# A change to a kernel

A Trainium2 kernel in raw Bass. Each change is traced through the code before it is run; then its result is given, and at the end why.

## The inputs

From the reference program:

~~~python
kernel_name = 'mk_recurrent_d2_jaxref_r8_6fe09d'
~~~

The reference program's inputs, by name, type and shape:

~~~text
L0_attn_x: float32 [2, 512, 256]
L0_attn_norm_scale: float32 [256]
L0_attn_in_proj_w: float32 [256, 1284]
L0_attn_conv_weight: float32 [4, 512]
L0_attn_conv_bias: float32 [512]
L0_attn_A_log: float32 [4]
L0_attn_dt_bias: float32 [4]
L0_attn_D: float32 [512]
L0_attn_out_proj_w: float32 [512, 256]
L0_ffn_gate_w: float32 [8, 256]
L0_ffn_fc1_w: float32 [8, 704, 256]
L0_ffn_fc2_w: float32 [8, 704, 256]
L0_ffn_proj_w: float32 [8, 256, 704]
L1_attn_Wq: float32 [2048, 256]
L1_attn_Wk: float32 [512, 256]
L1_attn_Wv: float32 [512, 256]
L1_attn_Wo: float32 [256, 2048]
L1_ffn_gamma: float32 [256]
L1_ffn_beta: float32 [256]
L1_ffn_weight: float32 [256, 256]
L1_ffn_bias: float32 [256]
L1_ffn_alpha: float32 [256]
~~~

## The kernel

This version passes the check below. Parts that the changes do not touch are left out, as marked.

~~~python
import concourse.bass as bass
from concourse import mybir
from contextlib import ExitStack
F32 = mybir.dt.float32
F32R = mybir.dt.float32r
BF16 = mybir.dt.bfloat16
U32 = mybir.dt.uint32
I32 = mybir.dt.int32
P = 128
BATCH, SEQ, C = 2, 512, 256
T = BATCH * SEQ
NT = T // P
TB = SEQ // P
KC = C // P
HALF = SEQ
DI, NH = 512, 4
NCH = DI // P
PROJ = 2 * DI + NH + 2 * P
DT0 = 2 * DI
B0, C0 = DT0 + NH, DT0 + NH + P
TAPS = 4
E, I = 8, 704
FULL = I // P
TAIL = I - FULL * P
NTAIL = E * TAIL // P
WM = 3 * C
FC2, PJ = C, 2 * C
H, KVH, HD = 32, 8, 64
GQ = H // KVH
GW = GQ * HD + 2 * HD
NR = GQ + 1
PAIRS = BATCH * GQ // 2
NCOL = P * TB * (TB + 1) // 2
PARAMS = {}
# ... lines 35 to 39 left out
NPARAM = _at
NCONST = 3 * P + E
NCOMB = E + NTAIL
NJ = 2 * T // P + E - 1
SLOTS = NJ * P
HC = FULL + 1
MASKED = -1e30
PROJS = [("ssm", m) for m in range(NCH)] + [("B", 0), ("C", 0)] + [("gate", m) for m in range(NCH)]
POFF = [P * j * (j + 1) // 2 for j in range(TB)]
SCORES = [[(0, 3, 0)], [(0, 2, 0), (0, 0, 3 * P)], [(0, 1, 0), (1, 1, 2 * P)], [(1, 3, 0)], [(1, 2, 0), (1, 0, 3 * P)]]
MASKS = [(3 * P, 3 * P), (2 * P, 2 * P), (P, 0), (3 * P, 3 * P), (2 * P, 2 * P)]
HEADS_AT = (3, 5)
TURNED = [[(0, 0, 0)], [(0, 1, 0), (0, 3, 3 * P)], [(1, 0, 0)], [(1, 1, 0), (1, 3, 3 * P)], [(0, 2, 0), (1, 2, 2 * P)]]
STEPS = 5 * PAIRS
LAG = 6
TO_V = 2
def schedule(kind):
    own = [(14, 0, "VO", 0, 0), (1, 8, "Kh", 1, 0), (2, 6, "Kl", 1, 0)]
    for r in range(PAIRS):
        for k in range(5):
            n = 5 * r + k
            own += [(n, 2, "S", r, k), (n, 4, "E", r, k), (n + LAG, 3, "T", r, k), (n + LAG + TO_V, 5, "A", r, k)]
        for h in range(2):
            own += [(5 * r + HEADS_AT[h], 5, "N", r, h)]
        own += [(5 * r + 4 + LAG + TO_V + 1, 1, "O", r, 0)]
    for b in range(BATCH):
        if kind != "first":
            own += [(10 * b + 2, 8, "Vh", b, 0), (10 * b + 3, 8, "Vl", b, 0)]
        for m in range(KC):
            own += [(10 * b + 9 + LAG + TO_V + 3 + m, 8.5, "W", b * KC + m, 0)]
    def half(i, n, slow):
        z = [(n, 8, "Q", i, 0), (n + 1, 8, "Q", i, 1), (n + 1, 8, "r", i, 0), (n + 2, 8, "r", i, 1), (n + 3, 6, "a", i, 0),
             (n + 4, 6, "a", i, 1), (n + 5, 8, "h", i, 0)]
        return z + [(n + 6, 6, "l", i, 0), (n + 6 + slow, 6, "l", i, 1)]
    ready = [(11, 8, "Kh", 2, 0), (12, 6, "Kl", 2, 0)]
    if kind == "first":
        ready += [(0, 7, "KW", 0, 0), (3, 0, "VQ", 0, 0)] + half(1, 0, 1) + half(2, 7, 0) + half(3, 13, 0)
        for b in range(BATCH):
            n = 3 + 7 * b
            for k in range(2):
                ready += [(n + k, 8.2, "Kq", b, k), (n + k + 1, 8.2, "Kr", b, k), (n + k + 4, 6.2, "Ka", b, k)]
        ready += [(1 + t, 8.95, "F", t, 0) for t in range(NT)]
        for k in range(KC * BATCH):
            ready += [(16 + k // 2, 8.4, "G", k, 0)]
    else:
        ready += [(0, 1, "VQ", 0, 0)] + half(2, 3, 0) + half(3, 13, 0)
    ends = [(4 + 2 * n, 8.6, "Z", n, 0) for n in range(KC * BATCH)]
    lists = {"first": [(own, False), (ready, False)], "middle": [(own, True), (own, False), (ready, False)],
             "last": [(own, True), (own, False)], "tail": [(own, True), (ends, False)]}[kind]
    picked = [(n - late * STEPS, p, late, op, i, k) for at, late in lists for n, p, op, i, k in at if (n >= STEPS) == late]
    return [z[2:] for z in sorted(picked, key=lambda z: z[:2])]
Q_MOVES = 4 * 16 * GQ
def q_moved(b, groups):
    return groups * Q_MOVES - (Q_MOVES // 2 if b == 0 else 0)
K_MOVES = 4 * 16
def layered_kernel(nc, x, params, consts, select, rope, w_in, w_out, w_moe, w_moe_tail, w_qkv, w_o, w_sign, out):
    ALU = mybir.AluOpType
    ACT = mybir.ActivationFunctionType
    AX = mybir.AxisListType
    ctx = ExitStack()
    with ctx:
        def sem(name):
            return ctx.enter_context(nc.semaphore(name))
        def sb(name, shape, dt=F32, scope=ctx):
            return scope.enter_context(nc.sbuf_tensor(name, shape, dt))
        bank = [ctx.enter_context(nc.psum_tensor(f"bank{i}", [P, HALF], F32)) for i in range(8)]
        cst = sb("cst", [P, NCONST])
        ident, upto, after = cst[:, 0:P], cst[:, P:2 * P], cst[:, 2 * P:3 * P]
# ... lines 108 to 126 left out
        def col(name, i=0):
            return par[:, PARAMS[name][0] + i:PARAMS[name][0] + i + 1]
        def cols(name):
            return par[:, PARAMS[name][0]:PARAMS[name][0] + PARAMS[name][1]]
# ... lines 131 to 168 left out
        BT = sb("BT", [P, T], F32, s1)
        CT = sb("CT", [P, T], F32, s1)
# ... lines 171 to 232 left out
        v_all = sb("v_all", [P, NT, KVH * HD], F32, s3)
        v_exp = sb("v_exp", [P, NT, HD], F32, s3)
        v_hi = sb("v_hi", [P, NT, 3 * HD], F32R, s3)
# ... lines 236 to 243 left out
        def k_mix(r, b):
            if r == 0:
                return prob[:, b, :, :].rearrange("p h n -> p (h n)")[:, 0:4 * HALF].rearrange("p (i j n) -> p i j n", i=2, j=2)
            return v_all[:, b * TB:(b + 1) * TB, :].rearrange("p (i j) n -> p i j n", i=2)
        s3.close()
        x_sorted = nc.dram_tensor("x_sorted", (SLOTS, C), F32, kind="Internal").ap()
        slot_row = nc.dram_tensor("slot_row", (SLOTS, 2), U32, kind="Internal").ap()
        y_rows = nc.dram_tensor("y_rows", (2 * T + SLOTS, C), F32, kind="Internal").ap()
        k_rows = nc.dram_tensor("k_rows", (KVH, HD // 2, 2, T), F32, kind="Internal").ap()
        v_rows = nc.dram_tensor("v_rows", (T, KVH * HD), F32, kind="Internal").ap()
        def sems(names):
            return (sem(n) for n in names.split())
# ... lines 256 to 287 left out
        v_full, v_copied, kx_full, kx_roped, kadd_done, k_in, khi_done, klo_done, vhi_done, vlo_done = sems(
            "v_full v_copied kx_full kx_roped kadd_done k_in khi_done klo_done vhi_done vlo_done")
# ... lines 290 to 301 left out
        def end_phase(eng):
            k = ends[eng.engine] = ends.get(eng.engine, 0) + 1
            eng.drain().then_inc(phase_done, 1)
            eng.wait_ge(phase_done, 5 * k)
        def stepper(eng, signal):
            n = [0]
            def then(ins):
                n[0] += 1
                ins.then_inc(signal, 1)
                eng.wait_ge(signal, n[0])
            return then
        vec = nc.vector
        TT, TS, STT = vec.tensor_tensor, vec.tensor_scalar, vec.scalar_tensor_tensor
# ... lines 315 to 317 left out
        def carried(c):
            return c - c // TB
        @block.sync
        def _(sp):
# ... lines 322 to 328 left out
            def load_wk(r, c, s, to):
                at = GQ * HD + s * HD // 2
                sp.dma_start(to.rearrange("p (g d) -> p g d", g=GQ),
                             w_qkv[r * GQ:(r + 1) * GQ, :, c, at:at + HD // 2].rearrange("g p d -> p g d")).then_inc(kv_in, 16)
# ... lines 333 to 351 left out
            def expert_rows(j):
                s = j % 3
                e = sp.value_load(owner[0:1, j:j + 1], min_val=0, max_val=E - 1)
                if j > 2:
                    sp.wait_ge(hid_full, 3 * j - 6)
                sp.dma_start(wm[:, s, :, 0:PJ], wv[bass.ds(e, 1), :, :, 0:PJ].rearrange("a i p n -> p (a i) n")).then_inc(expert_in[s], 16)
                for f in range(2):
                    sp.dma_start(wtl[:, s, :, f * TAIL:(f + 1) * TAIL],
                                 tails[bass.ds(e // 2, 1), bass.ds(e % 2, 1), :, 2 * f:2 * f + 2, :].rearrange(
                                     "a b p k q -> (a b p) k q")).then_inc(expert_in[s], 16)
            def expert_back(j):
                s = j % 3
                e = sp.value_load(owner[0:1, j:j + 1], min_val=0, max_val=E - 1)
                if j > 2:
                    sp.wait_ge(row_full, j - 2)
                sp.dma_start(wm[:, s, :, PJ:WM], wv[bass.ds(e, 1), :, :, PJ:WM].rearrange("a i p n -> p (a i) n")).then_inc(back_in[s], 16)
                sp.dma_start(ptl[TAIL:P, s, :], tail_rows[bass.ds(e // 2, 1), bass.ds(e % 2, 1), :, PJ:WM].rearrange(
                    "a b q n -> (a b q) n")).then_inc(back_in[s], 16)
# ... lines 370 to 376 left out
            sp.dma_start(xg[:, 4:NJ, :], xr[:, 4:NJ, :]).then_inc(xg_in[2], 16)
            with nc.allow_non_contiguous_dma(reason="one index and one weight per row"):
                sp.dma_start(to_row[:, :, :], slot_row.rearrange("(j p) a -> p j a", p=P)).then_inc(to_row_in, 16)
            expert_rows(2)
# ... lines 381 to 396 left out
            def move_q(g, b):
                hh = g * 2 + b
                for src, done in ((q_hi, qhi_done), (q_lo, qlo_done)):
                    at = 0 if src is q_hi else 2
                    sp.wait_ge(done, hh + 1 if at == 0 else hh * 2 + 2)
                    if at == 0 and g > 0:
                        sp.wait_ge(score_full, g * STEPS + (b * 10 + 10 - STEPS))
                    for i in range(2):
                        for h in range(2 if hh == 0 else 0, GQ):
                            sp.dma_start(qT[(at + i) * 32:(at + i + 1) * 32, b, h, :].bitcast(F32),
                                         src[h * 32:(h + 1) * 32, i, :].bitcast(F32)).then_inc(q_in[b], 16)
            def store_k(r, b):
                to = k_rows.rearrange("(r g) d i t -> r (g d) i t", r=2)[r, :, :, b * HALF:(b + 1) * HALF]
                sp.wait_ge(kadd_done, 4 * r + 2 * b + 2)
                sp.dma_start(to, k_mix(r, b)[:, :, 0, :]).then_inc(k_out[2 if r else b], 16)
            def spread_k(g, b):
                hh = g * 2 + b
                if hh > 0:
                    sp.wait_ge(klo_done, hh)
                for p in range(4):
                    src = k_rows[g, :, p % 2, b * HALF:(b + 1) * HALF] if g else k_mix(0, b)[0:32, p % 2, 0, :]
                    sp.dma_start(k_exp[p * 32:(p + 1) * 32, :], src).then_inc(k_in, 16)
            def load_v(g, b):
                sp.wait_ge(vlo_done, g * 2 + (b - 1))
                src = v_rows.rearrange("(t p) (g d) -> g p t d", p=P, d=HD)
                sp.dma_start(v_exp[:, b * TB:(b + 1) * TB, :], src[g, :, b * TB:(b + 1) * TB, :]).then_inc(v_in[b], 16)
            def load_wq(g):
                if g > 0:
                    sp.wait_ge(wqlo_done, g)
                for c in range(KC):
                    src = w_qkv[g, :, c, 0:GQ * HD]
                    for s in range(2):
                        sp.dma_start(wq_raw[:, c, s * P:(s + 1) * P].rearrange("p (h d) -> p h d", h=GQ),
                                     src.rearrange("p (h s d) -> p s h d", s=2, d=HD // 2)[:, s, :, :]).then_inc(wq_in, 16)
            def load_wo(g):
                if g > 0:
                    sp.wait_ge(wolo_done, g)
                sp.dma_start(wo_raw[:, :, :], w_o[g, :, :, :]).then_inc(wo_in, 16)
            load_wq(0)
            load_wo(0)
            for c in range(KC):
                for s in range(2):
                    load_wk(1, c, s, wk_raw[:, c, s * P:(s + 1) * P])
            def store_v(b):
                sp.wait_ge(v_copied, (b + 1) * TB)
                sp.dma_start(v_rows.rearrange("(t p) n -> p t n", p=P)[:, b * TB:(b + 1) * TB, :],
                             v_all[:, b * TB:(b + 1) * TB, :]).then_inc(v_out[b], 16)
            sp.wait_ge(kadd_done, 2)
            spread_k(0, 0)
            store_k(0, 0)
            move_q(0, 0)
            store_v(0)
            store_k(0, 1)
            spread_k(0, 1)
            store_v(1)
            load_wq(1)
            for b in range(BATCH):
                sp.wait_ge(v_out[b], 16)
            sp.wait_ge(k_out[0], 16)
            sp.wait_ge(k_out[1], 16)
            spread_k(1, 0)
            load_v(1, 0)
            load_wq(2)
            move_q(0, 1)
            store_k(1, 0)
            move_q(1, 0)
            store_k(1, 1)
            spread_k(1, 1)
            load_v(1, 1)
            load_wo(1)
            def group(g, more):
                move_q(g, 1)
                spread_k(g + 1, 0)
                load_v(g + 1, 0)
                if more:
                    load_wq(g + 2)
                move_q(g + 1, 0)
                spread_k(g + 1, 1)
                load_v(g + 1, 1)
                load_wo(g + 1)
# ... lines 477 to 480 left out
            for b in range(BATCH):
                sp.wait_ge(x_ready, NT // 2 + (b + 1) * TB // 2)
                ts = slice(b * TB, (b + 1) * TB)
                sp.dma_start(out.rearrange("(t p) c -> p t c", p=P)[:, ts, :], x_tok[:, ts, :]).then_inc(out_done, 16)
            sp.wait_ge(out_done, BATCH * 16)
        @block.vector
        def _(dve):
            then = stepper(dve, vstep)
            def norm_stats(src, ready=None):
                for t in range(NT):
                    if ready:
                        ready(t)
                    vec.bn_stats(stats[:, t, :], src[:, t, :]).then_inc(stat_ready, 1)
                norm_spread()
            def norm_spread():
                dve.wait_ge(stat_ready, NT * norms[0] + NT)
                for t in range(NT):
                    ins = vec.bn_aggr(mv[:, t, :], stats[:, t, :])
                    ins.then_inc(aggr_ready, 1)
                dve.wait_ge(aggr_ready, NT * norms[0] + NT)
                norms[0] += 1
            norms = [0]
            roots = [0]
            def rsqrt_asked(src, eps):
                TS(root_arg, src, eps, None, ALU.add).then_inc(var_ready, 1)
            def rsqrt_made(dst, ready=None):
                roots[0] += 1
                dve.wait_ge(root_ready, roots[0])
                then(vec.reciprocal(dst, root))
                then(TT(sv[:, 3, :], root_arg, dst, ALU.mult))
                then(TT(sv[:, 3, :], sv[:, 3, :], dst, ALU.mult))
                then(TS(sv[:, 3, :], sv[:, 3, :], -0.5, 1.5, ALU.mult, ALU.add))
                if ready:
                    TT(dst, dst, sv[:, 3, :], ALU.mult).then_inc(ready, 1)
                else:
                    then(TT(dst, dst, sv[:, 3, :], ALU.mult))
            def rsqrt(dst, src, eps):
                rsqrt_asked(src, eps)
                rsqrt_made(dst)
# ... lines 520 to 529 left out
            then(TT(sv[:, 7, :], rstd, rrms, ALU.mult))
            for src, scale, ready in ((h_tok, sv[:, 7, :], h_ready), (xn_tok, rstd, xn_ready)):
                for t in range(NT):
                    TS(src[:, t, :], x_tok[:, t, :], mv[:, t, 0:1], scale[:, t:t + 1], ALU.subtract, ALU.mult).then_inc(ready, 1)
            for k in range(KC * BATCH):
                b, c = k // KC, k % KC
                cs = slice(b * HALF, (b + 1) * HALF)
                dve.wait_ge(hi_done, k + 1)
                TT(hT_lo[:, c, cs], hT[:, c, cs], hT_hi[:, c, cs].bitcast(F32), ALU.subtract).then_inc(lo_done, 1)
# ... lines 539 to 605 left out
            def weigh_experts():
                dve.wait_ge(e2_ready, 1)
                then(TS(pr[:, 2, :], pr[:, 1, :], 1.0, None, ALU.add))
                dve.wait_ge(pool_ready, 5)
                vec.reciprocal(row_to[:, 0, :, 1].bitcast(F32), pr[:, 2, :]).then_inc(pr_ready, 1)
                dve.wait_ge(pr_ready, 1)
                TT(row_to[:, 1, :, 1].bitcast(F32), pr[:, 1, :], row_to[:, 0, :, 1].bitcast(F32), ALU.mult).then_inc(pr_ready, 1)
# ... lines 613 to 628 left out
            def lower_y(c):
                ts = slice(c * P, (c + 1) * P)
                dve.wait_ge(y_hi_done, c + 1)
                TT(y_lo[:, c % 3, :, :], gate[:, :, ts], y_hi[:, c % 3, :, :].bitcast(F32), ALU.subtract).then_inc(y_lo_done, 1)
            def residual(n):
                dve.wait_ge(s_full, n + 1)
                TT(s_tok[:, 2 * n:2 * n + 2, :], bank[6 + n % 2][:, :].rearrange("p (t c) -> p t c", c=C),
                   xn_tok[:, 2 * n:2 * n + 2, :], ALU.add).then_inc(s_part, 1)
# ... lines 637 to 650 left out
            def scan_back(c):
# ... lines 652 to 662 left out
                then(TT(dx[:, c % 2, :, :], yv, dx[:, c % 2, :, :], ALU.add))
                TT(gate[:, :, ts], dx[:, c % 2, :, :], gate[:, :, ts], ALU.mult).then_inc(y_ready, 1)
            for c in range(NT + 1):
                if c < NT:
# ... lines 667 to 680 left out
            def rows(j):
                dve.wait_ge(row_full, j + 1)
                if j > 1:
                    dve.wait_ge(row_out[j % 2], j // 2 * 16)
                TS(y_row[:, j % 2, :], bank[6][:, 0:C], to_row[:, j, 1:2].bitcast(F32), None, ALU.mult).then_inc(row_taken, 1)
            def centre_signs():
                dve.wait_ge(l1_in, 32)
                for i, (s, at) in enumerate(((0, 0), (1, 0), (1, HD // 2))):
                    vec.tensor_copy(rp4[:, i, :, :, :], rp[:, :, s, at:at + HD // 2].unsqueeze(2).to_broadcast(
                        [P, TB, 4, HD // 2])).then_inc(rp4_ready, 1)
                then(vec.reduce_sum(wst[:, :, 0:1], wsg, axis=AX.X))
                then(TS(wst[:, :, 1:2], wst[:, :, 0:1], 1.0 / C, None, ALU.mult))
                for m in range(KC):
                    TS(wcen[:, m, :], wsg[:, m, :], wst[:, m, 1:2], None, ALU.subtract).then_inc(wcen_ready, 1)
                TT(ab[:, :], cols("alpha"), cols("bias"), ALU.mult).then_inc(ab_ready, 1)
# ... lines 696 to 712 left out
            def mixed_pair(n):
                dve.wait_ge(pair_in[n], 32)
                ts = slice(2 * n, 2 * n + 2)
                TT(gate_y[:, ts, :], gy[:, 0, ts, :], gy[:, 1, ts, :], ALU.add).then_inc(mixed, 1)
            def add_pair(n):
                xt2, g2 = x_tok[:, 2 * n:2 * n + 2, :], gate_y[:, 2 * n:2 * n + 2, :]
                dve.wait_ge(gated, n + 1)
                then(TT(g2, g2, s_tok[:, 2 * n:2 * n + 2, :], ALU.mult))
                TT(xt2, xt2, g2, ALU.add).then_inc(x_ready, 1)
            def pair_stats(n):
                dve.wait_ge(x_ready, n + 1)
                for t in (2 * n, 2 * n + 1):
                    vec.bn_stats(stats[:, t, :], x_tok[:, t, :]).then_inc(stat_ready, 1)
# ... lines 726 to 742 left out
            def lower_norm(k):
                b, c = k // KC, k % KC
                cs = slice(b * HALF, (b + 1) * HALF)
                dve.wait_ge(hi_done, KC * BATCH + k + 1)
                TT(xnT_lo[:, c, cs], bank[k][:, :], xnT_hi[:, c, cs].bitcast(F32), ALU.subtract).then_inc(lo_done, 1)
            def rope_part(mix, x, k):
                TT(mix[:, 0, k, :], x, turns[:, k, :], ALU.mult)
                return TT(mix[:, 1, 1 - k, :], x, turns[:, 2 * (1 - k), :], ALU.mult)
            def rope_k(r, b, k, bk):
                dve.wait_ge(kx_full, 4 * r + 2 * b + k + 1)
                rope_part(k_mix(r, b), bk[:, :], k).then_inc(kx_roped, 1)
            def lower_v(g, b):
                ts = slice(b * TB, (b + 1) * TB)
                dve.wait_ge(vhi_done, g * 2 + (b + 1))
                src = v_all[:, ts, 0:HD] if g == 0 else v_exp[:, ts, :]
                TT(v_lo[:, ts, HD:2 * HD], src, v_hi[:, ts, HD:2 * HD].bitcast(F32), ALU.subtract).then_inc(vlo_done, 1)
            def rope_q(hh, k):
                dve.wait_ge(x_full[k], hh + 1)
                if not (isinstance(hh, int) and hh == 0):
                    dve.wait_ge(qlo_done, hh * 2)
                rope_part(q_mix, bank[6 + k][:, :], k).then_inc(x_roped[k], 1)
            def attend(now, steps):
                for late, op, i, k in steps:
                    g = now - 1 if late else now
                    q = g * PAIRS + i
                    u = q * 5 + k
                    if op == "S":
                        bk = bank[(i + k) % 2]
                        dve.wait_ge(score_full, u + 1)
                        segs = SCORES[k]
                        if k == 2:
                            vec.tensor_reduce(out=nmax[:, i % 2, :, 1:2], in_=bk[:, :].rearrange("p (h n) -> p h n", h=2),
                                              op=ALU.max, axis=AX.X, negate=True).then_inc(max_ready, 1)
                        else:
                            for h, j, at in segs:
                                ins = vec.tensor_reduce(out=nmax[:, i % 2, h, j:j + 1], in_=bk[:, at:at + (j + 1) * P],
                                                        op=ALU.max, axis=AX.X, negate=True)
                            ins.then_inc(max_ready, 1)
                    elif op == "N":
                        dve.wait_ge(exp_done, q * 5 + (HEADS_AT[k] + 2))
                        vec.reciprocal(rinv[:, i % 2, k, :], rsum[:, i % 2, k, :]).then_inc(rinv_ready, 1)
                    elif op == "T":
                        b_ = (i + k) % 4
                        dve.wait_ge(phi_done, u + 1)
                        TT(p_lo[:, b_, :], bank[2 + b_ % 2][:, :], p_hi[:, b_, :].bitcast(F32), ALU.subtract).then_inc(plo_done, 1)
                    elif op == "O":
                        b, m = i // 2, i % 2
                        dve.wait_ge(ohi_done, q + 1)
                        TT(o_lo[:, b, m, :], bank[4 + m][:, :], o_hi[:, b, m, :].bitcast(F32), ALU.subtract).then_inc(olo_done, 1)
                    elif op == "W":
                        b, m = i // KC, i % KC
                        cs = slice(b * HALF, (b + 1) * HALF)
                        dve.wait_ge(wo_full, g * (BATCH * KC) + (i + 2))
                        if g == 0:
                            vec.tensor_copy(sT[:, m, cs], bank[6 + m][:, :]).then_inc(w_added[m], 1)
                        else:
                            TT(sT[:, m, cs], sT[:, m, cs], bank[6 + m][:, :], ALU.add).then_inc(w_added[m], 1)
                    elif op == "r":
                        rope_q(now * 2 + i, k)
                    elif op == "Vl":
                        lower_v(now, i)
                    elif op == "Kr":
                        if k == 0:
                            dve.wait_ge(v_out[i], 16)
                        rope_k(1, i, k, bank[6 + k])
# ... lines 808 to 814 left out
                rope_q(0, k)
            dve.wait_ge(x_roped[1], 1)
            TT(q_mix[:, :, 0, :], q_mix[:, :, 0, :], q_mix[:, :, 1, :], ALU.add).then_inc(qadd_done, 2)
            lower_norm(2)
            dve.wait_ge(qhi_done, 1)
            for i in range(2):
                for h in range(2):
                    hs = slice(h * 32, (h + 1) * 32)
                    ins = TT(qT[(2 + i) * 32:(3 + i) * 32, 0, h, :], q_mix[hs, i, 0, :], q_hi[hs, i, :].bitcast(F32), ALU.subtract)
            ins.then_inc(q_first, 1)
            lower_norm(3)
            TT(q_lo[:, :, :], q_mix[:, :, 0, :], q_hi[:, :, :].bitcast(F32), ALU.subtract).then_inc(qlo_done, 2)
            for k in range(2):
                rope_k(0, 1, k, bank[4 + k])
            rsqrt_made(rrms, second_ready)
            for b in range(BATCH):
                lower_v(0, b)
            attend(0, schedule("first"))
            for gp in range(KVH // 2 - 1):
                for a in range(2):
                    attend(gp * 2 + (1 + a), schedule("middle"))
            attend(KVH - 1, schedule("last"))
            attend(KVH, schedule("tail"))
            for m in range(KC):
                dve.wait_ge(w_added[m], KVH * BATCH)
            for n in range(KC * BATCH):
                s, m = n // KC, n % KC
                cs = slice(s * HALF, (s + 1) * HALF)
                dve.wait_ge(g1_ready, KC * BATCH)
                TT(sT[:, m, cs], sT[:, m, cs], g1T[:, m, cs], ALU.mult).then_inc(sg_ready, 1)
            for n in range(NT // 2):
                dve.wait_ge(back_full, n + 1)
# ... lines 847 to 849 left out
        def _(act):
            actv = nc.scalar.activation
            def root(n):
                act.wait_ge(var_ready, n + 1)
                actv(sv[:, 2, :], sv[:, 0, :], ACT.Sqrt).then_inc(root_ready, 1)
# ... lines 855 to 860 left out
            for k in range(2 * KC * BATCH):
                b, c = k // KC % BATCH, k % KC
                cs = slice(b * HALF, (b + 1) * HALF)
                act.wait_ge(tr_full, k + 1)
                if k < KC * BATCH:
# ... lines 866 to 877 left out
            for b in range(BATCH):
                cs = slice(b * HALF, (b + 1) * HALF)
                for kind, m in PROJS:
                    bk = bank[2 + n % 6]
# ... lines 882 to 896 left out
            def upper_y(c):
                ts = slice(c * P, (c + 1) * P)
                act.wait_ge(y_ready, c + 1)
                if c > 2:
                    act.wait_ge(s_full, (c - 3) // 2 + 1)
                actv(y_hi[:, c % 3, :, :], gate[:, :, ts], ACT.Copy).then_inc(y_hi_done, 1)
            act.wait_ge(diff_ready, 1)
            actv(pr[:, 1, :], pr[:, 0, :], ACT.Exp).then_inc(e2_ready, 1)
# ... lines 905 to 925 left out
            def turned_x(j):
                act.wait_ge(xg_full, j + 1)
                if j > 1:
                    act.wait_ge(hid_full, 3 * j - 3)
                actv(xgT[:, j % 2, :, :], bank[7][:, 0:KC * P].rearrange("p (k n) -> p k n", k=KC), ACT.Copy).then_inc(xgT_ready, 1)
# ... lines 931 to 966 left out
            end_phase(act)
            def split_wq(g):
                act.wait_ge(wq_in, g * 64 + 64)
                if not (isinstance(g, int) and g == 0):
                    act.wait_ge(x_full[1], g * 2)
                actv(wq_hi[:, :, :], wq_raw[:, :, :], ACT.Copy).then_inc(wqhi_done, 1)
            def copy_v(t):
                act.wait_ge(v_full, t + 1)
                actv(v_all[:, t, :], bank[t // TB * 2 + t % 2][:, :], ACT.Copy).then_inc(v_copied, 1)
            def upper_q(now, i):
                hh = now * 2 + i
                act.wait_ge(qadd_done, hh * 2 + 2)
                if i > 0:
                    act.wait_ge(q_in[(i - 1) % 2], q_moved((i - 1) % 2, now + (i + 1) // 2))
                actv(q_hi[:, :, :], q_mix[:, :, 0, :], ACT.Copy).then_inc(qhi_done, 1)
            def upper_k(now, i):
                hh = now * 2 + i
                act.wait_ge(k_in, hh * K_MOVES + K_MOVES)
                if not (isinstance(now, int) and now * STEPS + i * 10 - 10 <= 0):
                    act.wait_ge(score_full, now * STEPS + (i * 10 - 10))
                actv(kT[:, i % 2, 0, :], k_exp[:, :], ACT.Copy).then_inc(khi_done, 1)
            def attend(now, steps):
                for late, op, i, k in steps:
                    g = now - 1 if late else now
                    q = g * PAIRS + i
                    u = q * 5 + k
                    if op == "E":
                        bk = bank[(i + k) % 2]
                        act.wait_ge(max_ready, u + 1)
                        if k == 0 and (not isinstance(g, int) or q > 1):
                            act.wait_ge(pt_full, q * 5 - 5)
                        if k == 0 and isinstance(g, int) and q < 2:
                            act.wait_ge(k_out[q], 16)
                        for h, j, at in SCORES[k]:
                            ins = actv(prob[:, i % 2, h, POFF[j]:POFF[j] + (j + 1) * P], bk[:, at:at + (j + 1) * P], ACT.Exp,
                                       bias=nmax[:, i % 2, h, j:j + 1], accum_out=rsum[:, i % 2, h, j:j + 1])
                        ins.then_inc(exp_done, 1)
                    elif op == "T":
                        b_ = (i + k) % 4
                        act.wait_ge(pt_full, u + 1)
                        act.wait_ge(av_done, u + 1)
                        actv(p_hi[:, b_, :], bank[2 + b_ % 2][:, :], ACT.Copy).then_inc(phi_done, 1)
                    elif op == "O":
                        b, m = i // 2, i % 2
                        act.wait_ge(av_done, q * 5 + 9)
                        if m == 0 and not (isinstance(g, int) and b * KC + g * (BATCH * KC) <= 1):
                            act.wait_ge(wo_full, g * (BATCH * KC) + (b * KC - 1))
                        actv(o_hi[:, b, m, :], bank[4 + m][:, :], ACT.Copy).then_inc(ohi_done, 1)
                    elif op == "VO":
                        act.wait_ge(wo_in, g * 16 + 16)
                        act.wait_ge(wo_full, g * (BATCH * KC) + 1)
                        actv(wo_hi[:, :, :], wo_raw[:, :, :], ACT.Copy).then_inc(wohi_done, 1)
                    elif op == "VQ":
                        split_wq(now + 1)
                    elif op == "KW":
                        act.wait_ge(kv_in, 160)
                        actv(wk_raw[:, :, :], wk_raw[:, :, :], ACT.Copy, scale=HD ** -0.5).then_inc(k_scaled, 1)
                        act.wait_ge(k_scaled, 2)
                        actv(wk_hi[:, :, :], wk_raw[:, :, :], ACT.Copy).then_inc(w_hi_done, 1)
                    elif op == "h":
                        upper_q(now, i)
                    elif op == "Kh":
                        upper_k(now, i)
                    elif op == "Vh":
                        ts = slice(i * TB, (i + 1) * TB)
                        act.wait_ge(v_in[i], now * 16)
                        act.wait_ge(av_done, now * STEPS + (10 * i - 6))
                        actv(v_hi[:, ts, HD:2 * HD], v_exp[:, ts, :], ACT.Copy).then_inc(vhi_done, 1)
                    elif op == "F":
                        act.wait_ge(second_ready, 1)
                        actv(xn2[:, i, :], xn1[:, i, :], ACT.Copy, scale=sv[:, 5, i:i + 1]).then_inc(h_ready, 1)
                    elif op == "G":
                        b, c = i // KC, i % KC
                        act.wait_ge(tr_full, 3 * KC * BATCH + i + 1)
                        actv(signT[:, c, b * HALF:(b + 1) * HALF], bank[6 + i % 2][:, :], ACT.Sign, scale=col("gamma", c),
                             bias=col("beta", c)).then_inc(sign_ready, 1)
                    elif op == "Z":
                        m, s = i // 2, i % 2
                        act.wait_ge(sign_full, i + 1)
                        actv(g1T[:, m, s * HALF:(s + 1) * HALF], bank[i % 2][:, :], ACT.Silu,
                             scale=col("alpha", m), bias=ab[:, m:m + 1]).then_inc(g1_ready, 1)
            root(2)
            split_wq(0)
            for k in range(KC * BATCH):
                b, c = k // KC, k % KC
                act.wait_ge(tr_full, 2 * KC * BATCH + k + 1)
                actv(xnT_hi[:, c, b * HALF:(b + 1) * HALF], bank[k][:, :], ACT.Copy).then_inc(hi_done, 1)
            root(3)
            actv(sv[:, 8, :], ones[:, 0:NT], ACT.Exp)
            copy_v(0)
            copy_v(1)
            upper_q(0, 0)
            for i in range(2):
                for h in range(2):
                    hs = slice(h * 32, (h + 1) * 32)
                    ins = actv(qT[i * 32:(i + 1) * 32, 0, h, :], q_mix[hs, i, 0, :], ACT.Copy)
            ins.then_inc(q_first, 1)
            upper_k(0, 0)
            for t in range(2, NT):
                copy_v(t)
            act.wait_ge(vpad_ready, 4)
            for b in range(BATCH):
                ts = slice(b * TB, (b + 1) * TB)
                act.wait_ge(v_copied, (b + 1) * TB)
                actv(v_hi[:, ts, HD:2 * HD], v_all[:, ts, 0:HD], ACT.Copy).then_inc(vhi_done, 1)
            act.sem_inc(exp_done, 2)
            act.wait_ge(ab_ready, 1)
            attend(0, schedule("first"))
            for gp in range(KVH // 2 - 1):
                for a in range(2):
                    attend(gp * 2 + (1 + a), schedule("middle"))
            attend(KVH - 1, schedule("last"))
            attend(KVH, schedule("tail"))
        @block.gpsimd
        def _(gp_):
            GT = pool.tensor_tensor
            pool.memset(zeros[:, :], 0.0).then_inc(pool_ready, 1)
            pool.iota(tile_no[:, :], [[1, NJ]], base=0, channel_multiplier=0).then_inc(pool_ready, 1)
            pool.iota(row_to[:, :, :, 0], [[T, 2], [P, NT]], base=0, channel_multiplier=1).then_inc(pool_ready, 1)
            pool.memset(spare_to[:, :, 1].bitcast(F32), 0.0).then_inc(pool_ready, 1)
# ... lines 1087 to 1091 left out
            def first_tap(b):
                for m in range(NCH):
                    gp_.wait_ge(ssm_in, b * NCH + m + 1)
                    pool.tensor_scalar(xs[:, m, b * HALF:(b + 1) * HALF], ssm[:, m, TAPS - 1:TAPS - 1 + SEQ],
                                       col("conv_w", m * TAPS + TAPS - 1), col("conv_b", m), ALU.mult, ALU.add).then_inc(conv_start, 1)
# ... lines 1097 to 1099 left out
            def decay(c):
                if c > 1:
                    gp_.wait_ge(decay_full, c - 1)
                GT(decay_in[:, c % 2, :, :], upto.unsqueeze(1).to_broadcast([P, NH, P]),
                   dts[:, 7, c, :].unsqueeze(2).to_broadcast([P, NH, P]), ALU.mult).then_inc(decay_ready, 1)
            def send(t):
                for k in range(2):
                    to = bass.IndirectOffsetOnAxis(ap=slot_u[:, 2 * t + k:2 * t + k + 1], axis=0)
                    pool.indirect_dma_start(out=x_sorted, out_offset=to, in_=xn_tok[:, t, :], in_offset=None).then_inc(sent, 16)
                    pool.indirect_dma_start(out=slot_row, out_offset=to, in_=row_to[:, k, t, :], in_offset=None).then_inc(sent, 16)
            decay(0)
            for c in range(NT):
                ts = slice(c * P, (c + 1) * P)
                if c + 1 < NT:
                    decay(c + 1)
# ... lines 1115 to 1127 left out
                if c % TB:
                    GT(c_dec[:, c % 2, :, :], since[:, c % 2, :, :], CT[:, ts].unsqueeze(1).to_broadcast([P, NH, P]),
                       ALU.mult).then_inc(cdec_ready, 1)
            end_phase(gp_)
# ... lines 1132 to 1139 left out
            end_phase(gp_)
            for v in (v_hi, v_lo):
                for z in (0, 2):
                    pool.memset(v[:, :, z * HD:(z + 1) * HD].bitcast(F32), 0.0).then_inc(vpad_ready, 1)
            def split_wq(g):
                gp_.wait_ge(wqhi_done, g + 1)
                GT(wq_lo[:, :, :], wq_raw[:, :, :], wq_hi[:, :, :].bitcast(F32), ALU.subtract).then_inc(wqlo_done, 1)
            def lower_k(hh, b):
                gp_.wait_ge(khi_done, hh + 1)
                GT(kT[:, b, 1, :], k_exp[:, :], kT[:, b, 0, :].bitcast(F32), ALU.subtract).then_inc(klo_done, 1)
            def add_k(r, b, k):
                mix = k_mix(r, b)
                gp_.wait_ge(kx_roped, 4 * r + 2 * b + 2)
                GT(mix[:, k, 0, :], mix[:, k, 0, :], mix[:, k, 1, :], ALU.add).then_inc(kadd_done, 1)
            def attend(now, steps):
                for late, op, i, k in steps:
                    g = now - 1 if late else now
                    q = g * PAIRS + i
                    hh = now * 2 + i
                    if op == "N":
                        gp_.wait_ge(rinv_ready, q * 2 + (k + 1))
                        for j in range(TB):
                            seg = prob[:, i % 2, k, POFF[j]:POFF[j] + (j + 1) * P]
                            ins = GT(seg, seg, rinv[:, i % 2, k, j:j + 1].to_broadcast([P, (j + 1) * P]), ALU.mult)
                        ins.then_inc(prob_ready, 1)
                    elif op == "VO":
                        gp_.wait_ge(wohi_done, g + 1)
                        GT(wo_lo[:, :, :], wo_raw[:, :, :], wo_hi[:, :, :].bitcast(F32), ALU.subtract).then_inc(wolo_done, 1)
                    elif op == "VQ":
                        split_wq(now + 1)
                    elif op == "a":
                        gp_.wait_ge(x_roped[1], hh + 1)
                        GT(q_mix[:, k, 0, :], q_mix[:, k, 0, :], q_mix[:, k, 1, :], ALU.add).then_inc(qadd_done, 1)
                    elif op == "l":
                        gp_.wait_ge(qhi_done, hh + 1)
                        GT(q_lo[:, k, :], q_mix[:, k, 0, :], q_hi[:, k, :].bitcast(F32), ALU.subtract).then_inc(qlo_done, 1)
                    elif op == "Kl":
                        lower_k(hh, i % 2)
                    elif op == "KW":
                        gp_.wait_ge(w_hi_done, 4)
                        GT(wk_lo[:, :, :], wk_raw[:, :, :], wk_hi[:, :, :].bitcast(F32), ALU.subtract).then_inc(w_lo_done, 1)
                    elif op == "Ka":
                        add_k(1, i, k)
# ... lines 1183 to 1195 left out
        def _(pe):
            def tr(dst, src):
                return nc.tensor.transpose(dst, src, ident)
            def split3(dst, w_h, w_l, m_h, m_l, start, stop):
                mm(dst, w_l, m_h, start=start, stop=False)
                mm(dst, w_h, m_l, start=False, stop=False)
                return mm(dst, w_h, m_h, start=False, stop=stop)
            pe.wait_ge(cst_in, 16)
            for k in range(2 * KC * BATCH):
                b, c = k // KC % BATCH, k % KC
                src, ready = (h_tok, h_ready) if k < KC * BATCH else (xn_tok, xn_ready)
                pe.wait_ge(ready, (b + 1) * TB)
                for t in range(TB):
                    ins = tr(bank[k][:, t * P:(t + 1) * P], src[:, b * TB + t, c * P:(c + 1) * P])
# ... lines 1210 to 1246 left out
            def out_rows(t):
                if t == 0:
                    pe.wait_ge(w_lo_done, 2)
                if t > 3 and t % 2 == 0:
                    pe.wait_ge(s_part, t // 2 - 1)
                pe.wait_ge(y_lo_done, t + 1)
                for k in range(NCH):
                    ins = split3(bank[6 + t // 2 % 2][:, t % 2 * C:(t % 2 + 1) * C], y_hi[:, t % 3, k, :], y_lo[:, t % 3, k, :],
                                 w_out_hi[:, k, :], w_out_lo[:, k, :], k == 0, k == NCH - 1)
                if t % 2:
                    ins.then_inc(s_full, 1)
# ... lines 1258 to 1266 left out
            def scan_front(c):
# ... lines 1268 to 1276 left out
                if c:
                    pe.wait_ge(cbm_ready, c)
                mm(bank[2][:, 0:P], BT[:, ts], CT[:, ts], start=True, stop=True).then_inc(cb_full, 1)
                pe.wait_ge(xs_ready, (c // TB + 1) * NCH)
                if c:
# ... lines 1282 to 1312 left out
            def turn_x(j):
                pe.wait_ge(xg_in[min((j + 3) // 4, 2)] if j < 4 else xg_in[2], 16)
                if j > 0:
                    pe.wait_ge(xgT_ready, j)
                for c in range(KC):
                    ins = tr(bank[7][:, c * P:(c + 1) * P], xg[:, j, c * P:(c + 1) * P])
                ins.then_inc(xg_full, 1)
# ... lines 1320 to 1326 left out
                def part(dst, w):
                    for c in range(KC):
                        ins = mm(dst, w(c), xgT[:, u, c, :], start=c == 0, stop=c == KC - 1)
                    return ins
# ... lines 1331 to 1339 left out
            def project(j):
                s, u = j % 3, j % 2
                pe.wait_ge(back_in[s], 32 * (j // 3 + 1))
                pe.wait_ge(hE_done, 2 * j + 2)
                if j > 0:
                    pe.wait_ge(row_taken, j)
                for i in range(HC):
                    ins = mm(bank[6][:, 0:C], hE[:, u, i * P:(i + 1) * P], wm[:, s, i, PJ:WM] if i < FULL else ptl[:, s, :],
                             start=i == 0, stop=i == HC - 1)
                ins.then_inc(row_full, 1)
# ... lines 1350 to 1370 left out
            end_phase(pe)
            def turn_norm(k, ready, bk):
                b, c = k // KC, k % KC
                pe.wait_ge(ready, (NT if ready is h_ready else NT) + (b + 1) * TB)
                for t in range(TB):
                    ins = tr(bk[:, t * P:(t + 1) * P], xn1[:, b * TB + t, c * P:(c + 1) * P])
                ins.then_inc(tr_full, 1)
            def on_rows(dst, w_h, w_l, b):
                cs = slice(b * HALF, (b + 1) * HALF)
                for c in range(KC):
                    ins = split3(dst, w_h(c), w_l(c), xnT_hi[:, c, cs], xnT_lo[:, c, cs], c == 0, c == KC - 1)
                return ins
            def make_q(hh, b, k):
                on_rows(bank[6 + k][:, :], lambda c: wq_hi[:, c, k * P:(k + 1) * P], lambda c: wq_lo[:, c, k * P:(k + 1) * P], b).then_inc(x_full[k], 1)
            def make_k(r, b, k, bk):
                w_h, w_l = (wk_hi, wk_lo) if r else (kv_hi[:, 0, :, :], kv_lo[:, 0, :, :])
                on_rows(bk[:, :], lambda c: w_h[:, c, k * P:(k + 1) * P], lambda c: w_l[:, c, k * P:(k + 1) * P], b).then_inc(kx_full, 1)
            def make_v(t):
                if t % TB > 1:
                    pe.wait_ge(v_copied, t - 1)
                ts = slice(t * P, (t + 1) * P)
                for c in range(KC):
                    ins = split3(bank[t // TB * 2 + t % 2][:, :], xnT_hi[:, c, ts], xnT_lo[:, c, ts], kv_hi[:, 1, c, :], kv_lo[:, 1, c, :],
                                 c == 0, c == KC - 1)
                ins.then_inc(v_full, 1)
            def attend(now, steps, held):
                for late, op, i, k in steps:
                    g = now - 1 if late else now
                    q = g * PAIRS + i
                    u = q * 5 + k
# ... lines 1401 to 1404 left out
                    if op == "S":
                        if k == 0 and q == 0:
                            pe.wait_ge(q_first, 2)
                        elif k == 0 and (i % 2 == 0 or q == 1):
                            pe.wait_ge(q_in[b], q_moved(b, now + 1))
                        if k == 0 and i % 2 == 0:
                            pe.wait_ge(klo_done, now * 2 + (b + 1))
                        pe.wait_ge(exp_done, u + 1)
                        for h, j, at in SCORES[k]:
                            n = (j + 1) * P
                            dst = bank[(i + k) % 2][:, at:at + n]
                            qs = qT[:, b, 2 * (i % 2) + h, j * P:(j + 1) * P]
                            mm(dst, qs, kT[:, b, 0, 0:n], start=(h, j, at) == SCORES[k][0], stop=False)
                            mm(dst, qs, kT[:, b, 1, 0:n], start=False, stop=False)
                        lo, moved = MASKS[k]
                        mm(bank[(i + k) % 2][:, lo:HALF], mask_b[:, :], id_b[:, moved:moved + HALF - lo], start=False,
                           stop=True).then_inc(score_full, 1)
                    elif op == "T":
                        if k in (0, 2):
                            pe.wait_ge(prob_ready, q * 2 + (1 if k == 0 else 2))
                        pe.wait_ge(plo_done, u + 1)
                        for h, j, at in TURNED[k]:
                            for r in range(j, TB):
                                ins = tr(bank[2 + (i + k) % 2][:, at + (r - j) * P:at + (r - j + 1) * P],
                                         prob[:, i % 2, h, POFF[r] + j * P:POFF[r] + (j + 1) * P])
                        ins.then_inc(pt_full, 1)
                    elif op == "A":
                        pe.wait_ge(plo_done, u + 3)
                        if k == 0:
                            pe.wait_ge(olo_done, q + 1)
                            if i % 2 == 0:
                                pe.wait_ge(vlo_done, g * 2 + (b + 1))
                        b_ = (i + k) % 4
                        for h, j, at in TURNED[k]:
                            n = (TB - j) * P
                            dst = bank[4 + i % 2][:, j * P:j * P + n]
                            vs = slice(HD, 3 * HD) if h == 0 else slice(0, 2 * HD)
                            last = k == 4 and h == 1
                            ins = split3(dst, v_hi[:, b * TB + j, vs], v_lo[:, b * TB + j, vs], p_hi[:, b_, at:at + n],
                                         p_lo[:, b_, at:at + n], k == 0, last)
                        ins.then_inc(av_done, 1)
# ... lines 1446 to 1455 left out
                    elif op == "Q":
                        hh = now * 2 + i
                        if k == 0 and i % 2 == 0:
                            pe.wait_ge(wqlo_done, now + (i // 2 + 1))
                        make_q(hh, i % 2, k)
                        held[k] = (x_roped[k], hh + 1)
# ... lines 1462 to 1475 left out
                        ins.then_inc(sign_full, 1)
            for k in range(KC * BATCH):
                turn_norm(k, xn_ready, bank[k])
            pe.wait_ge(lo_done, KC * BATCH + 2)
            for k in range(2):
                make_k(0, 0, k, bank[4 + k])
            pe.wait_ge(wqlo_done, 1)
            for k in range(2):
                make_q(0, 0, k)
            for t in range(TB):
                make_v(t)
            pe.wait_ge(lo_done, 2 * KC * BATCH)
            pe.wait_ge(kx_roped, 2)
            for k in range(2):
                make_k(0, 1, k, bank[4 + k])
            for t in range(TB, NT):
                make_v(t)
            pe.sem_inc(plo_done, 2)
            pe.sem_inc(olo_done, 2)
            pe.sem_inc(av_done, 4)
            pe.sem_inc(wo_full, 1)
            pe.wait_ge(mask_ready, 2)
            pe.wait_ge(v_copied, NT)
            pe.wait_ge(kx_roped, 4)
            attend(0, schedule("first"), [(x_roped[k], 1) for k in range(2)])
            pe.wait_ge(sign_ready, KC * BATCH)
            for gp in range(KVH // 2 - 1):
                for a in range(2):
                    now = gp * 2 + (1 + a)
                    attend(now, schedule("middle"), [(x_roped[k], now * 2 + 2) for k in range(2)])
            attend(KVH - 1, schedule("last"), [(x_roped[k], KVH * 2) for k in range(2)])
            pe.wait_ge(exp_done, KVH * STEPS + 2)
            pe.wait_ge(turns_ready, 2)
            attend(KVH, schedule("tail"), [(w_added[m], (KVH - 1) * BATCH) for m in range(KC)])
            for n in range(NT // 2):
                pe.wait_ge(sg_ready, KC * (n // (TB // 2) + 1))
                for j in range(2 * KC):
                    t, m = 2 * n + j // KC, j % KC
# ... lines 1514 to 1520 left out
    after = p[:, None] > p[None, :]
# ... lines 1522 to 1535 left out
def kernel(**inputs):
# ... lines 1537 to 1540 left out
    def by_column(v):
        return v.reshape(-1, P).T
    def rows(v):
        return np.broadcast_to(v, (P, v.shape[0]))
# ... lines 1545 to 1554 left out
    def chunks(f, n):
        return f.reshape(n, P, KC, P).transpose(0, 3, 2, 1).reshape(n, P, C)
    cut = FULL * P
# ... lines 1558 to 1572 left out
    args = [nc.dram_tensor(k, v.shape, mybir.dt.from_np(v.dtype), kind="ExternalInput").ap() for k, v in sent.items()]
    args.append(nc.dram_tensor("out_x", (T, C), F32, kind="ExternalOutput").ap())
# ... lines 1575 to 1578 left out
~~~

## The check

Each version is built for the chip and then run in the instruction-level simulator with its race detector on. The run must end, and the outputs must be finite and agree with the reference within bounds. A version can fail by a data race, a semaphore race, a deadlock, NaN or inf, wrong values, a read of memory that it has not written, or a refusal by the build. The simulator fills memory that was never written with NaN and refuses most reads of bytes that still belong to an earlier tile. The race detector takes semaphore waits and drains, with what follows from them, as order. Queue order serves between TensorE's matmuls and transposes, except in the row-tile case below; on another engine it does not order a compute instruction's write after an earlier compute instruction's read, whatever the distance. It also counts as data races, when nothing orders them, two engines on one PSUM bank and 32-partition quadrant, reads included; two matmuls from different row tiles of one tiling mode into one bank and quadrant; and two Pool instructions in which different Q7 cores both read or both write the same 16 partitions, the cores being counted from each operand's start partition. A wait on an engine's compute instruction covers its earlier compute instructions. Most reads of SBUF or PSUM bytes last written under another tensor's name are refused, padding included.

## Change 1, to the kernel above

~~~diff
--- before.py
+++ after.py
@@ -79,6 +79,7 @@
             for k in range(2):
                 ready += [(n + k, 8.2, "Kq", b, k), (n + k + 1, 8.2, "Kr", b, k), (n + k + 4, 6.2, "Ka", b, k)]
         ready += [(1 + t, 8.95, "F", t, 0) for t in range(NT)]
+        ready += [(t - TB, 8.3, "Vp", t, 0) for t in range(TB, NT)] + [(4, 8.5, "Vh", 1, 0), (5, 8.5, "Vl", 1, 0)]
         for k in range(KC * BATCH):
             ready += [(16 + k // 2, 8.4, "G", k, 0)]
     else:
@@ -448,8 +449,8 @@
             store_v(0)
             store_k(0, 1)
             spread_k(0, 1)
+            load_wq(1)
             store_v(1)
-            load_wq(1)
             for b in range(BATCH):
                 sp.wait_ge(v_out[b], 16)
             sp.wait_ge(k_out[0], 16)
@@ -827,8 +828,7 @@
             for k in range(2):
                 rope_k(0, 1, k, bank[4 + k])
             rsqrt_made(rrms, second_ready)
-            for b in range(BATCH):
-                lower_v(0, b)
+            lower_v(0, 0)
             attend(0, schedule("first"))
             for gp in range(KVH // 2 - 1):
                 for a in range(2):
@@ -979,6 +979,10 @@
                 if i > 0:
                     act.wait_ge(q_in[(i - 1) % 2], q_moved((i - 1) % 2, now + (i + 1) // 2))
                 actv(q_hi[:, :, :], q_mix[:, :, 0, :], ACT.Copy).then_inc(qhi_done, 1)
+            def first_v(b):
+                ts = slice(b * TB, (b + 1) * TB)
+                act.wait_ge(v_copied, (b + 1) * TB)
+                actv(v_hi[:, ts, HD:2 * HD], v_all[:, ts, 0:HD], ACT.Copy).then_inc(vhi_done, 1)
             def upper_k(now, i):
                 hh = now * 2 + i
                 act.wait_ge(k_in, hh * K_MOVES + K_MOVES)
@@ -1027,6 +1031,10 @@
                         upper_q(now, i)
                     elif op == "Kh":
                         upper_k(now, i)
+                    elif op == "Vp":
+                        copy_v(i)
+                    elif op == "Vh" and now == 0:
+                        first_v(i)
                     elif op == "Vh":
                         ts = slice(i * TB, (i + 1) * TB)
                         act.wait_ge(v_in[i], now * 16)
@@ -1062,13 +1070,10 @@
                     ins = actv(qT[i * 32:(i + 1) * 32, 0, h, :], q_mix[hs, i, 0, :], ACT.Copy)
             ins.then_inc(q_first, 1)
             upper_k(0, 0)
-            for t in range(2, NT):
+            for t in range(2, TB):
                 copy_v(t)
             act.wait_ge(vpad_ready, 4)
-            for b in range(BATCH):
-                ts = slice(b * TB, (b + 1) * TB)
-                act.wait_ge(v_copied, (b + 1) * TB)
-                actv(v_hi[:, ts, HD:2 * HD], v_all[:, ts, 0:HD], ACT.Copy).then_inc(vhi_done, 1)
+            first_v(0)
             act.sem_inc(exp_done, 2)
             act.wait_ge(ab_ready, 1)
             attend(0, schedule("first"))
@@ -1419,7 +1424,11 @@
                         lo, moved = MASKS[k]
                         mm(bank[(i + k) % 2][:, lo:HALF], mask_b[:, :], id_b[:, moved:moved + HALF - lo], start=False,
                            stop=True).then_inc(score_full, 1)
+                    elif op == "Vp":
+                        make_v(i)
                     elif op == "T":
+                        if q < 2 and k == 0:
+                            pe.wait_ge(v_copied, NT)
                         if k in (0, 2):
                             pe.wait_ge(prob_ready, q * 2 + (1 if k == 0 else 2))
                         pe.wait_ge(plo_done, u + 1)
@@ -1488,14 +1497,12 @@
             pe.wait_ge(kx_roped, 2)
             for k in range(2):
                 make_k(0, 1, k, bank[4 + k])
-            for t in range(TB, NT):
-                make_v(t)
             pe.sem_inc(plo_done, 2)
             pe.sem_inc(olo_done, 2)
             pe.sem_inc(av_done, 4)
             pe.sem_inc(wo_full, 1)
             pe.wait_ge(mask_ready, 2)
-            pe.wait_ge(v_copied, NT)
+            pe.wait_ge(v_copied, TB)
             pe.wait_ge(kx_roped, 4)
             attend(0, schedule("first"), [(x_roped[k], 1) for k in range(2)])
             pe.wait_ge(sign_ready, KC * BATCH)
~~~

### Trace

1. Hunks in order.
 - `schedule`: "first" gains `Vp` for t=4..7 at n=0..3 (priority 8.3), `Vh` i=1 at n=4 and `Vl` i=1 at n=5 (both 8.5).
 - SP: `load_wq(1)` moves ahead of `store_v(1)`; touches wq_in, wqlo_done, v_copied, v_out.
 - DVE: only `lower_v(0, 0)` remains before attend; touches v_all, v_lo, vlo_done.
 - ACT: new `first_v(b)`; branches for `Vp` and for `Vh` with now==0; the preamble loop copies only t=2,3, and the preamble then runs `first_v(0)`.
 - PE: new `Vp` branch calling `make_v(i)`; `T` with q<2, k==0 waits `v_copied, NT`.
 - PE preamble: `make_v(4..7)` removed; the v_copied wait drops from NT=8 to TB=4. Banks 0 to 3 are involved.

2. Does each engine handle the new entries? PAIRS=4 and STEPS=20, so n=0..5 is never late, and "first" takes `(ready, False)`. ACT and PE have `Vp`. DVE's and Pool's printed branches have none, so they skip it. DVE's `Vl` calls `lower_v(now, i)` = `lower_v(0, 1)`, which takes v_all because g==0. The "middle" entries have now>=1 and reach the old `Vh` branch. vhi_done therefore goes 1 (half 0), 2 (half 1), then 3 for group 1, as `g * 2 + (b + 1)` expects.

3. Banks 0 and 1: could the first score overwrite an uncopied v tile? make_v(0..3) fill banks 0,1,0,1. S writes bank[(i+k)%2]. The wait `pe.wait_ge(v_copied, TB)` needs four ACT copies; only ACT increments v_copied, in order t=0..3. All reads of banks 0 and 1 are then finished. Closed.

4. Banks 2 and 3: make_v(4) and (5) have no v_copied wait, since t%TB is 0 and 1. The previous contents are the transposes k=2,3, read by ACT (hi_done) and by DVE `lower_norm`. PE still executes `pe.wait_ge(lo_done, 2 * KC * BATCH)` = 8 ahead of attend, and each lower_norm waited for hi_done. make_v(6) waits v_copied>=5, so the copy of t=4 has left bank 2; make_v(7) waits 6, so t=5 has left bank 3. The next writer is T at n=6, bank 2, with u=0: its new wait is v_copied>=8. T(0,1) to bank 3 comes after it on PE. DVE and ACT use banks 2/3 only after pt_full. make_k(0,1) sits in banks 4/5 and Q, Kq in 6/7. No shared bank remains unordered.

5. Deadlock, ACT against PE. PE order: n=0 S, Q, Vp4; n=1 S, Q, Vp5; n=2 S, Vp6 (v_copied>=5); n=3 S, Kq, Vp7 (v_copied>=6). ACT: n=0 E, KW, Vp4; n=1 E, Kh, Vp5, F; n=2 E, Vp6, F; n=3 VQ, E, Vp7, F; n=4 E, Vh, F. Vp6 on PE needs ACT's n=0 copy, which needs v_full>=5 from PE's n=0. Vp7 on PE needs ACT's n=1 copy, behind Kh with k_in>=128. That comes from `spread_k(0, 1)`, whose predecessors need v_copied>=4, kadd_done>=4 and klo_done>=1, all produced by preamble work. No cycle.

6. Deadlock, ACT VQ at n=3 with priority 0, ahead of Vp7. `split_wq(1)` waits wq_in>=128 and x_full[1]>=2. x_full[1]=2 comes from PE's Q at n=1. wq_in 128 needs `load_wq(1)`. SP now issues it before `store_v(1)`, so SP is not stuck on v_copied>=8, which ACT reaches only after VQ. load_wq(1) itself waits wqlo_done>=1, a preamble product. Afterwards store_v(1) waits 8, which Vp7 supplies. The swapped order breaks precisely the cycle the move would have made.

7. SP after that: v_out, k_out, spread_k(1,0) with klo_done>=2 (Pool n=2), load_v(1,0) with vlo_done>=1 (lower_v(0,0)), load_wq(2) with wqlo_done>=2 (Pool VQ), move_q(0,1) with qhi_done>=2 (ACT h at n=5). ACT's E for q=1 wants k_out[1], issued before store_v(1). PE's S for q=1 wants q_in[0]>=256-128=128, supplied by move_q(0,0). DVE's Kr at n=4 wants v_out[0], from store_v(0), and kx_full>=5, from PE n=3. Every producer is reached.

8. Can k_mix(1, b) clobber v_all? It is a view of `v_all[:, b*TB:(b+1)*TB, :]`. Kr b=0 at n=4,5 writes tiles 0..3 while ACT copies and reads tiles 4..7: disjoint. Its readers of half 0 are store_v(0) (v_out[0]), first_v(0) (vhi_done>=1 waited by DVE) and lower_v(0,0), considered next.

9. DVE write after DVE read: lower_v(0,1) now reads half 1 at n=5, and Kr b=1 writes it at n=11. Queue order does not serve here. Chain: DVE S u=6 follows Vl and brings max_ready to 7; ACT E u=6 waits for 7 and makes exp_done 2+7=9; PE S u=8 waits exp_done>=9 and makes score_full 9; DVE S u=8 waits for 9 at n=8. A wait on a compute instruction covers earlier compute instructions of the engine, so the read is complete before n=11. For half 0: S u=0, E u=0 (exp_done 3), PE S u=2, DVE S u=2 at n=2, before n=4. The DMA read of half 1 is covered by `dve.wait_ge(v_out[i], 16)`, and ACT's read by vhi_done>=2 inside lower_v. Closed.

10. Who writes what the consumers read? ACT's first_v(1) waits v_copied>=8, so v_all tiles 4..7 are complete under that name. PE's A for i=2 (n=18) waits vlo_done>=2; DVE had waited vhi_done>=2, so v_hi and v_lo half 1 are both covered. The pad columns are covered by `act.wait_ge(vpad_ready, 4)`, ahead of both first_v calls. load_v(1,1) waits vlo_done>=2, as before.

11. Operands of the later make_v: xnT_hi/lo stay in use by Q throughout; kv_hi[:,1] and kv_lo[:,1] have no writer under those names in the printed attend code, where KW writes wk_raw, wk_hi and wk_lo. The allocations behind those names are left out. PE lines 1401 to 1404 are also left out. They presumably hold the `held` wait. If they applied to Vp, Vp4 would wait for x_roped[0]>=2, which DVE gives at n=1 only after PE's next S. The printed lines do not show that, and it is not assumed.

12. Legality: the operands and engines are unchanged. ACT reads PSUM and SBUF, PE writes fp32 PSUM within one bank, and no space is added.

13. Weighing: no fault is established. The riskiest new access is DVE's late read of v_all half 1 before Kr overwrites it, closed by `dve.wait_ge(score_full, u + 1)` at u=8 together with PE's `exp_done` wait. Banks 2 and 3 are closed by T's `pe.wait_ge(v_copied, NT)`. The forecast is a pass, with the unprinted `held` lines and allocations as residual doubt.

Verdict before the run: it passes the check (chance of passing: 87 in 100).

### Result

The version passed the check. It also gave the right result on a Trainium2 chip.

## Why change 1 passed

A near version deadlocked:

~~~text
DeadlockException: Deadlock detected!
simulate(): machine quiescent with 45 timeline(s) still parked — deadlock:
  core 0 I-1618: parked on SemWait { wait: SyncWait { sync_type: semaphore, id: 216, ant_name: Some("v_copied"), wait_mode: sem_ge_imm, wait_value: Some(8), wait_reg: None }, receive_overhead_ns: 0 }
  core 0 I-2893: parked on SemWait { wait: SyncWait { sync_type: semaphore, id: 243, ant_name: Some("score_full"), wait_mode: sem_ge_imm, wait_value: Some(6), wait_reg: None }, receive_overhead_ns: 7 }
[cut]
~~~

From that version to this one:

~~~diff
--- before.py
+++ after.py
@@ -450,6 +450,6 @@
             store_k(0, 1)
             spread_k(0, 1)
+            load_wq(1)
             store_v(1)
-            load_wq(1)
             for b in range(BATCH):
                 sp.wait_ge(v_out[b], 16)
~~~

The easiest place to break is the Sync queue. Once tiles 4 to 7 are copied inside ACT's `attend`, `store_v(1)` waits for `v_copied` 8. The last copy, `Vp` t=7, stands at n=3 with priority 8.3, behind `VQ` at n=3 with priority 0. `VQ` runs `split_wq(1)`, whose `act.wait_ge(wq_in, g * 64 + 64)` needs 128. The first `load_wq` gives 64; the rest comes from `load_wq(1)`. Placing `load_wq(1)` before `store_v(1)` supplies it.

The near version has these two calls the other way round. Sync parks on `v_copied` 8, as printed, while ACT, having made seven copies, waits for `wq_in` 128. ACT's E for u=3 follows `VQ`, so `exp_done` stops at 2+3=5. PE can issue S for u=4 but not u=5, and `score_full` stops at 5. The parked wait for `score_full` 6 is likely DVE's S at u=5.

In the kernel before the change, `store_v(1)` could come first because ACT made all eight copies before `attend`. The rule comes from the code: each queue waits in its written order. The message confirms the stall.

The other risks close too: T's `pe.wait_ge(v_copied, NT)` guards banks 2 and 3, and the score chain orders DVE's late read of `v_all` before `Kr`.

The trace in hindsight. The forecast was right, and step 6 decided it. It found `VQ` ahead of `Vp` t=7, the need for `wq_in` 128, and the cycle that the old Sync order would have made. The recount agrees: `split_wq(1)` needs 128 and `x_full[1]` 2, make_v(6) and (7) need `v_copied` 5 and 6, and in step 9 `exp_done` is 2+7=9 with `Kr` for b=1 at n=11. Step 11 rested on left-out lines and a guess, "They presumably hold the `held` wait"; the pass settles that no such wait blocks `Vp` fatally, and that the unseen allocations do no harm here. Step 5 took `klo_done` 1 from left-out preamble work, which the run also bears out. Step 13 ranked the `v_all` read above the Sync order, though the near run shows the latter was the live hazard.

To carry over. When copies move from a preamble into an engine's scheduled loop, find each DMA-queue wait on their count. Check that no load queued behind that wait feeds an instruction standing ahead of the last copy on the copying engine.
